# A change to a kernel

A Trainium2 kernel in Tile. Each change is traced through the code before it is run; then its result is given, and at the end why.

## The inputs

From the reference program:

~~~python
kernel_name = 'mk_flamingo_gated_d4_seqx_r8_4cd68b'
~~~

The reference program's inputs, by name, type and shape:

~~~text
x: float32 [16, 128, 128]
ctx_1024: float32 [16, 128, 128]
mask_1x1xSxS2_ik0: int32 [1, 1, 128, 128]
g_xattn: float32 [4]
g_ffn: float32 [4]
L0_ffn_Wr: float32 [128, 8]
L0_ffn_Wg: float32 [8, 128, 256]
L0_ffn_Wu: float32 [8, 128, 256]
L0_ffn_Wd: float32 [8, 256, 128]
L1_xattn_hW: float32 [128, 128]
L1_xattn_hb: float32 [128]
L1_xattn_cW: float32 [128, 128]
L1_xattn_cb: float32 [128]
L1_xattn_qW: float32 [128, 128]
L1_xattn_qb: float32 [128]
L1_xattn_kW: float32 [128, 128]
L1_xattn_kb: float32 [128]
L1_xattn_vW: float32 [128, 128]
L1_xattn_vb: float32 [128]
L1_xattn_oW: float32 [128, 128]
L1_xattn_ob: float32 [128]
L1_ffn_router_w: float32 [16, 128]
L1_ffn_bias: float32 [16]
L1_ffn_gate_w: float32 [16, 128, 128]
L1_ffn_up_w: float32 [16, 128, 128]
L1_ffn_down_w: float32 [16, 128, 128]
L1_ffn_sh_gate_w: float32 [128, 256]
L1_ffn_sh_up_w: float32 [128, 256]
L1_ffn_sh_down_w: float32 [256, 128]
L2_xattn_Wq: float32 [128, 128]
L2_xattn_bq: float32 [128]
L2_xattn_Wk: float32 [128, 128]
L2_xattn_bk: float32 [128]
L2_xattn_Wv: float32 [128, 128]
L2_xattn_bv: float32 [128]
L2_xattn_Wo: float32 [128, 128]
L2_xattn_bo: float32 [128]
L2_ffn_slot_init: float32 [64, 128]
L2_ffn_slot_scale: float32 [64, 1]
L2_ffn_w1: float32 [64, 256]
L2_ffn_b1: float32 [64]
L2_ffn_w2: float32 [64, 64]
L2_ffn_b2: float32 [64]
L2_ffn_gru_wih: float32 [384, 128]
L2_ffn_gru_whh: float32 [384, 128]
L2_ffn_gru_bih: float32 [384]
L2_ffn_gru_bhh: float32 [384]
L2_ffn_wv: float32 [128, 128]
L2_ffn_bv: float32 [128]
L2_ffn_wo: float32 [128, 128]
L2_ffn_bo: float32 [128]
L2_ffn_tau: float32 [1]
L3_xattn_w_q: float32 [128, 128]
L3_xattn_b_q: float32 [128]
L3_xattn_w_k: float32 [128, 128]
L3_xattn_b_k: float32 [128]
L3_xattn_w_v: float32 [128, 128]
L3_xattn_b_v: float32 [128]
L3_xattn_w_o: float32 [128, 128]
L3_xattn_b_o: float32 [128]
L3_ffn_gate_w: float32 [32, 128]
L3_ffn_gate_bias: float32 [32]
L3_ffn_w_gate: float32 [32, 64, 128]
L3_ffn_w_up: float32 [32, 64, 128]
L3_ffn_w_down: float32 [32, 128, 64]
L3_ffn_sh_gate: float32 [128, 128]
L3_ffn_sh_up: float32 [128, 128]
L3_ffn_sh_down: float32 [128, 128]
~~~

## The kernel

This version passes the check below. Parts that the changes do not touch are left out, as marked.

~~~python
from contextlib import ExitStack
import numpy as np
import concourse.bass as bass
import concourse.tile as tile
from concourse import mybir
from concourse._compat import with_exitstack
from concourse.masks import make_identity
F32 = mybir.dt.float32
BF16 = mybir.dt.bfloat16
I32 = mybir.dt.int32
AF = mybir.ActivationFunctionType
ALU = mybir.AluOpType
AX = mybir.AxisListType
P = 128
B = 16
GB = 4
NG = B // GB
GT = GB * P
D = 128
CH = 512
EPS = 1e-5
NH = 16
DK = 8
NSLOT = 64
LOWEST = -3.0e38
BIG = 2.0**100
PIECE = 1
LAG = 2
COLS = ["hb", "cb", "qb", "kb", "bq2", "bk2", "bq3", "bk3", "ihr", "ihz", "ihn", "hhr", "hhz", "hhn"]
ROWS = [
# ... lines 31 to 33 left out
NROWS = sum(n for _, n in ROWS)
CONSTS = [("hm", 4), ("up", 128), ("lt4", 16), ("lt8", 64), ("lt16", 256)]
NCONSTS = sum(n for _, n in CONSTS)
def offsets(pack):
    at, n = {}, 0
    for name, width in pack:
        at[name] = (n, width)
        n += width
    return at
@with_exitstack
def flamingo(ctx, tc, x_in, ctx_in, mask_in, w1, w2, w3, wslot, wsmall, slots, cols_in, rows_in, consts_in,
             gu0, dn0, gu1, dn1, gu3, dn3, out):
# ... lines 46 to 63 stand in the diff
        a = ap.unsqueeze(axis)
        shape = list(a.shape)
        shape[axis] = n
        return a.to_broadcast(shape)
    def mm(o, l, r, start=True, stop=True):
        nc.tensor.matmul(out=o, lhsT=l, rhs=r, start=start, stop=stop)
    def load(name, src, dtype=F32):
        t = const.tile(list(src.shape), dtype, tag=name, name=name)
# ... lines 72 to 92 stand in the diff
        return t
    def weights_by_head(name, src):
        t = blank(name, [P, 4, P])
        for n in range(2):
            for s in range(2):
                o = t[:, 2 * n + s, :].rearrange("p (i x) -> p i x", i=4)
                a = src[:, n * D + 64 * s:n * D + 64 * s + 64].rearrange("p (j i d) -> p j i d", j=2, i=4)
# ... lines 100 to 116 stand in the diff
    SL = load("slots", slots)
    W3, W3H = load("w3", w3[:, 2 * D:3 * D]), weights_by_head("w3h", w3)
# ... lines 119 to 125 stand in the diff
        return rows[:, at:at + n]
    def col(name):
        i = COLS.index(name)
        return cols[:, i:i + 1]
    def con(name):
        at, n = CON[name]
        return consts[:, at:at + n]
    ident = const.tile([P, P], F32, tag="ident", name="ident")
# ... lines 134 to 144 left out
    tgf = const.tile([P, 4], F32, tag="tgf", name="tgf")
    nc.scalar.activation(tgf[:], row("gf"), AF.Tanh)
    def gated_row(name, gate):
        t = const.tile([P, D], F32, tag="g" + name, name="g" + name)
        nc.vector.tensor_scalar(t[:], row(name), gate, None, ALU.mult)
        return t
    ob1 = gated_row("ob", tgx[:, 1:2])
# ... lines 152 to 191 stand in the diff
        n = o.shape[2]
        p = mm_tile()
        mm(p[:, :n], w, src)
        for j in range(2):
            nc.vector.tensor_scalar(o[:, j, :], p[:, :n], con("hm")[:, j:j + 1], hcol[f"{name}{s}{j}"], ALU.mult, ALU.add)
    def transpose_probs(p, np_, nk):
        pt = split(tr_tile())
        for j in range(4):
            nc.tensor.transpose(pt[:nk, j, :np_], p[:np_, j, :nk], ident[:np_, :np_])
        o = work.tile([P, 4, P], F32, tag="pts", name="pts", bufs=3)
        nc.any.tensor_copy(o[:nk, :, :np_], pt[:nk, :, :np_])
        return o
    def softmax_exp(s, n, scale):
        k = s.shape[2]
        mx = small.tile([P, 4], F32, tag="mx", name="mx")
        nc.vector.tensor_reduce(mx[:, :n], s, AX.X, ALU.max)
        e = work.tile([P, CH], F32, tag="se", name="se")
        e3 = e[:, :n * k].rearrange("p (n k) -> p n k", n=n)
        nc.vector.tensor_tensor(e3, s, bc(mx[:, :n], 2, k), ALU.subtract)
# ... lines 211 to 217 stand in the diff
        vj, vi = bc(v[:], 2, n), bc(v[:], 3, n)
        nc.vector.tensor_tensor(g4, vj, vi, ALU.is_gt)
        nc.vector.tensor_tensor(e4, vj, vi, ALU.is_equal)
        e3 = eq.rearrange("p (t k) -> p t k", t=GB)
        nc.gpsimd.tensor_tensor(e3, e3, bc(lt, 1, GB), ALU.mult)
# ... lines 223 to 238 stand in the diff
        p = split(mm_tile()[:, :GB * n])
        for t in range(GB):
# ... lines 241 to 267 stand in the diff
        pairs = small.tile([P, GB * ngrp, 6], F32, tag="pairs", name="pairs")
        nc.vector.tensor_tensor(pairs[:, :, 0:3], s3[:, :, 0:3], s3[:, :, 1:4], ALU.add)
        nc.vector.tensor_tensor(pairs[:, :, 3:5], s3[:, :, 0:2], s3[:, :, 2:4], ALU.add)
        nc.vector.tensor_tensor(pairs[:, :, 5:6], s3[:, :, 0:1], s3[:, :, 3:4], ALU.add)
        gs = small.tile([P, GB, ngrp], F32, tag="gs", name="gs")
        nc.vector.tensor_reduce(gs[:].rearrange("p t g -> p (t g)"), pairs[:], AX.X, ALU.max)
        gm = earlier_or_greater(gs, ngrp, lt, top_grp, "g" + tag)
        gf = small.tile([P, GB, ngrp], F32, tag="gf", name="gf")
        nc.vector.tensor_scalar(gf[:], gm[:], fill, fill, ALU.mult, ALU.subtract)
        m = small.tile([P, GB, n], F32, tag="m", name="m")
        m3 = m[:].rearrange("p t (g k) -> p (t g) k", g=ngrp)
        flat = lambda a: a[:].rearrange("p t g -> p (t g)")
        nc.vector.tensor_tensor(m3, s3, bc(flat(gm), 2, n // ngrp), ALU.mult)
        nc.vector.tensor_tensor(m3, m3, bc(flat(gf), 2, n // ngrp), ALU.add)
        if topk == 8:
            sel, _ = top8(m, n, tag)
        else:
# ... lines 285 to 296 stand in the diff
        if width >= P:
            sides = [(slice(0, P), rows_d[:])]
        else:
            two = rows_d[:].rearrange("(e s) t -> s e t", s=P // width)
            sides = [(slice(i * width, (i + 1) * width), two[i]) for i in range(P // width)]
# ... lines 302 to 373 stand in the diff
    own = blank("own", [P, 4, 32])
    for r in range(4):
        nc.gpsimd.memset(own[:, r, DK * r:DK * r + DK], 1.0)
    perm = work.tile([P, 2, P], F32, tag="pts", name="perm", bufs=3)
    nc.gpsimd.memset(perm[:], 0.0)
    for s in range(2):
# ... lines 380 to 383 left out
    at = COLS.index("bq2")
    pp = tr_tile()
# ... lines 386 to 398 left out
    def values(n, h0, nh, src, bias):
        o = vp[:, 0:n, 24:].rearrange("p t (h x) -> p t h x", h=NH)[:, :, h0:h0 + nh, 0:DK]
        shape = dict(t=n, h=nh)
        nc.vector.tensor_tensor(o, src.rearrange("p (t h d) -> p t h d", **shape),
                                bias.rearrange("p (t h d) -> p t h d", **shape), ALU.add)
    def value(rows, t, h):
        at = 24 + 32 * h - DK * (h % 4)
# ... lines 406 to 424 stand in the diff
        cT = const.tile([P, GT], F32, tag=f"cT{g}", name=f"cT{g}")
        nc.any.tensor_copy(cT[:], pt[:])
        CT.append(cT)
        xn = normed(g)
        ps = split(mm_tile())
        for t in range(GB):
            b = cT[:, t * P:(t + 1) * P]
            mm(ps[:, t, :], b, b)
        sm = work.tile([P, GB, P], F32, tag="pts", name="sm", bufs=3)
        nc.vector.tensor_tensor(sm[:], ps, bc(tri[:], 1, GB), ALU.mult)
        po = split(acc_tile())
        for t in range(GB):
            mm(po[:, t, :], sm[:, t, :], xn[:, t, :])
# ... lines 438 to 445 stand in the diff
        nc.vector.tensor_copy(l[:], p)
# ... lines 447 to 462 stand in the diff
        v = act.tile([P, GB, D], F32, tag="a3", name="v1")
        nc.vector.tensor_tensor(v[:], pv, bc(row("vb"), 1, GB), ALU.add)
        ps = split(mm_tile())
        for t in range(GB):
            b = slice(t * P, (t + 1) * P)
            mm(ps[:, t, :], qT[:, b], kT[:, b])
        e = softmax_exp(ps, GB, float(np.float32(1.0) / np.sqrt(np.float32(D))))
        pn = over_sum(e, P, "sm2", work)
        pts = transpose_probs(pn, P, P)
        po = acc_tile()
        for t in range(GB):
            mm(po[:, t * P:(t + 1) * P], v[:, t, :], pts[:, t, :])
        aT = act.tile([P, GT], F32, tag="oT", name="aT")
        nc.vector.tensor_tensor(aT[:], po[:], qT[:], ALU.add)
        py = split(mm_tile())
# ... lines 478 to 488 stand in the diff
    nc.vector.tensor_reduce(some[:], maskf[:], AX.X, ALU.max)
    anyr = const.tile([P, P], F32, tag="mscale", name="anyr")
    nc.vector.tensor_scalar(anyr[:], ones[:], some[:], None, ALU.mult)
    nc.vector.tensor_scalar(maskf[:], maskf[:], some[:], None, ALU.subtract)
    pp = tr_tile()
    mm(pp[:, 0:P], anyr[:], ident[:])
    someb = const.tile([P, P], F32, tag="mbias", name="someb")
    nc.vector.tensor_copy(someb[:], pp[:, 0:P])
    pp = tr_tile()
    nc.tensor.transpose(pp[:, 0:P], maskf[:], ident[:])
    mbT = const.tile([P, P], BF16, tag="mbT", name="mbT")
    nc.vector.tensor_scalar(mbT[:], pp[:, 0:P], BIG, None, ALU.mult)
    mb = const.tile([P, P], BF16, tag="mb", name="mb")
    nc.vector.tensor_scalar(mb[:], maskf[:], BIG, None, ALU.mult)
    identb = const.tile([P, P], BF16, tag="identb", name="identb")
    nc.vector.tensor_copy(identb[:], ident[:])
    bvr = const.tile([P, GB, D], F32, tag="bvr", name="bvr")
# ... lines 506 to 516 stand in the diff
            nc.vector.scalar_tensor_tensor(split(qT[:, s, :]), split(p), hcol[f"bq2{s}"], bc(someb[:], 1, GB),
                                           ALU.add, ALU.mult)
            keys_by_head(kTm[:, s], W2H[:, 2 + s, :], CT[g][:], "bk2", s)
        pv = mm_tile()
        for t in range(GB):
            mm(pv[:, t * P:(t + 1) * P], CT[g][:, t * P:(t + 1) * P], w(W2, 0))
        values(GB, 0, NH, pv[:], bvr)
        oT = act.tile([P, GT], F32, tag="oT", name="oT2")
        for t in range(GB):
# ... lines 526 to 537 left out
            pt = tr_tile()
# ... lines 539 to 542 left out
            for i in range(4):
                nc.tensor.matmul(out=split(ps[i]), lhsT=identb[:], rhs=bc(mbT[:], 1, 4), start=True, stop=False,
                                 skip_group_check=True)
            for s in range(2):
                for j in range(2):
                    for i in range(4):
# ... lines 549 to 559 stand in the diff
        for t in range(GB):
            mm(py[:, t, :], oT[:, t * P:(t + 1) * P], w(W2, 1))
        add_gated(g, py, tgx[:, 2:3])
    S = const.tile([NSLOT, D], F32, tag="S", name="S")
    nc.vector.tensor_scalar(S[:], SL[:, 0:D], SL[:, D:D + 1], None, ALU.mult)
    w2T, b1 = SL[:, D + 1:D + 1 + NSLOT], SL[:, D + 1 + NSLOT:D + 2 + NSLOT]
# ... lines 566 to 568 left out
    pp = mm_tile()
# ... lines 570 to 572 left out
    pp = mm_tile()
# ... lines 574 to 576 left out
    pp = tr_tile()
    nc.tensor.transpose(pp[:, :NSLOT], S[:], ident[:NSLOT, :NSLOT])
    hsT = const.tile([P, NSLOT], F32, tag="hsT", name="hsT")
    nc.vector.tensor_copy(hsT[:], pp[:, :NSLOT])
    pp = mm_tile()
    for i in range(3):
        mm(pp[:, i * NSLOT:(i + 1) * NSLOT], w(WS, 3 + i), hsT[:])
# ... lines 584 to 597 stand in the diff
        mm(ph[:NSLOT, :], w1a, xnT[:])
        hT = act.tile([NSLOT, GT], F32, tag="a0", name="hTs")
        nc.scalar.activation(hT[:], ph[:NSLOT, :], AF.Gelu, bias=c1[:])
# ... lines 601 to 611 stand in the diff
            mm(pi4[:, 0, t, :], xn[:, t, :], alpha[:, t, :])
            mm(pi4[:, 1, t, :], ones[:], alpha[:, t, :])
        wg = work.tile([P, 2, N4], F32, tag="se", name="wg")
        ws, giT = wg[:, 0, :], wg[:, 1, :]
        nc.vector.tensor_scalar(ws, pi[:, N4:], 1e-8, None, ALU.add)
        nc.vector.reciprocal(ws, ws)
        nc.vector.tensor_tensor(giT, pi[:, :N4], ws, ALU.mult)
        prz, pn = mm_tile(), mm_tile()
# ... lines 620 to 646 stand in the diff
            b = slice(t * P, (t + 1) * P)
            mm(po[:, b], sv[:, t, :], alT[:, b])
        oT = act.tile([P, GT], F32, tag="oT", name="oT")
        nc.any.tensor_copy(oT[:], po[:])
        py = split(mm_tile())
        for t in range(GB):
            mm(py[:, t, :], oT[:, t * P:(t + 1) * P], w(WS, 7))
        add_gated(g, py, tgf[:, 2:3])
    HALF = P // 2
    bv3r = const.tile([P, GB + 2, 64], F32, tag="bv3r", name="bv3r")
# ... lines 657 to 670 stand in the diff
        nc.scalar.activation(qa, p[:], AF.Identity, bias=hcol["bq30"])
        p = mm_tile()
        mm(p[:, :G2], W3H[:, 1, :], xnT[:, 0:GT:2])
        nc.scalar.activation(qb, p[:, :G2], AF.Identity, bias=hcol["bq31"])
        keys_by_head(ka, W3H[:, 2, :], CT[g][:], "bk3", 0)
        keys_by_head(kb, W3H[:, 3, :], even, "bk3", 1)
# ... lines 677 to 683 left out
        oa = act.tile([P, 2, P], F32, tag="oT", name="oa3")
        ob = act.tile([P, 2, HALF], F32, tag="a0", name="ob3")
        for p in range(2):
# ... lines 687 to 695 left out
            pt = tr_tile()
# ... lines 697 to 699 left out
            nc.vector.tensor_tensor(qa[:, pb], pt[:, 0:2 * P], qa[:, pb], ALU.add)
            ps = [mm_tile() for _ in range(4)]
            for u in range(2):
                b = slice((2 * p + u) * P, (2 * p + u + 1) * P)
                for j in range(2):
                    for i in range(4):
# ... lines 706 to 716 stand in the diff
        for p in range(2):
            for u in range(2):
                b = slice((2 * p + u) * HALF, (2 * p + u + 1) * HALF)
                for i in range(4):
                    rr = slice(32 * i, 32 * i + 32)
                    nc.tensor.matmul(out=ps[i][u * HALF:(u + 1) * HALF, p], lhsT=qb[rr, b], rhs=kb[rr, :, b],
# ... lines 723 to 725 left out
        pt = tr_tile()
# ... lines 727 to 729 left out
        ps = [mm_tile()[:, 0:G2].rearrange("p (a k) -> p a k", a=4) for _ in range(4)]
        for p in range(2):
            for j in range(2):
                for u in range(2):
                    b = slice((2 * p + u) * HALF, (2 * p + u + 1) * HALF)
                    for i in range(4):
# ... lines 736 to 748 stand in the diff
        pz = [mm_tile() for _ in range(2)]
        for p in range(2):
            at = slice(p * HALF, (p + 1) * HALF)
            mm(pz[p][:, 0:P], ob[at].rearrange("p u q -> p (u q)"), WO3[at, 1, :])
        z = act.tile([P, 2, D], F32, tag="a1", name="z3")
# ... lines 754 to 780 stand in the diff
    def gate_up(gate, up, more=None):
        parts = []
        for c in range(0, gate.shape[1], CH):
            parts += [gate[:, c:c + CH], up[:, c:c + CH]]
        return cat(parts + list(more or ()))
    def down(*parts):
        a = np.concatenate(parts, axis=0)
        return np.ascontiguousarray(a.reshape(-1, P, D).transpose(1, 0, 2))
# ... lines 789 to 801 left out
    cols = [x1("hb"), x1("cb"), x1("qb"), x1("kb"), x2("bq"), x2("bk"), x3("b_q"), x3("b_k")]
    cols += list(s("gru_bih").reshape(3, D)) + list(s("gru_bhh").reshape(3, D))
    a["cols"] = np.ascontiguousarray(np.stack(cols, axis=1))
    rows = [f("g_xattn"), f("g_ffn"), s("tau"), f("L1_ffn_bias"), f("L3_ffn_gate_bias"), s("b2")]
# ... lines 806 to 808 left out
    up = np.zeros((P, P), np.float32)
    for q in range(P):
        at = max((q + 0.5) * 0.5 - 0.5, 0.0)
# ... lines 812 to 814 left out
    lt = [np.tile(np.tri(n, k=-1, dtype=np.float32).reshape(1, -1), (P, 1)) for n in (4, 8, 16)]
# ... lines 816 to 824 left out
def kernel(**inputs):
# ... lines 826 to 829 left out
    for name, a in _arrays(inputs).items():
        arrays[f"in_{name}"] = np.ascontiguousarray(a)
        args.append(nc.dram_tensor(f"in_{name}", a.shape, mybir.dt.from_np(a.dtype), kind="ExternalInput").ap())
# ... lines 833 to 840 left out
~~~

## The check

Each version is built for the chip and then run in the instruction-level simulator with its race detector on. The run must end, and the outputs must be finite and agree with the reference within bounds. A version can fail by a data race, a semaphore race, a deadlock, NaN or inf, wrong values, a read of memory that it has not written, or a refusal by the build. The simulator fills memory that was never written with NaN and refuses most reads of bytes that still belong to an earlier tile. Tile gives a tile its slot at its first write; tiles of one tag take their slots in the order in which the code first writes them, while other ready work may be reordered; a deadlock over slots is found when the kernel is built. The race detector takes semaphore waits and drains, with what follows from them, as order. Queue order serves between TensorE's matmuls and transposes, except in the row-tile case below; on another engine it does not order a compute instruction's write after an earlier compute instruction's read, whatever the distance. It also counts as data races, when nothing orders them, two engines on one PSUM bank and 32-partition quadrant, reads included; two matmuls from different row tiles of one tiling mode into one bank and quadrant; and two Pool instructions in which different Q7 cores both read or both write the same 16 partitions, the cores being counted from each operand's start partition. A wait on an engine's compute instruction covers its earlier compute instructions. Most reads of SBUF or PSUM bytes last written under another tensor's name are refused, padding included.

## Change 1, to the kernel above

~~~diff
--- before.py
+++ after.py
@@ -46,18 +46,23 @@
     nc = tc.nc
     PSUM = bass.MemoryType.PSUM
     const = ctx.enter_context(tc.tile_pool(name="const", bufs=1))
-    wffn = ctx.enter_context(tc.tile_pool(name="wffn", bufs=1))
+    wffn = ctx.enter_context(tc.tile_pool(name="wffn", bufs=4))
     act = ctx.enter_context(tc.tile_pool(name="act", bufs=2))
     work = ctx.enter_context(tc.tile_pool(name="work", bufs=2))
     small = ctx.enter_context(tc.tile_pool(name="small", bufs=2))
-    ps_mm = ctx.enter_context(tc.tile_pool(name="ps_mm", bufs=6, space=PSUM))
-    ps_acc = ctx.enter_context(tc.tile_pool(name="ps_acc", bufs=2, space=PSUM))
+    ps_mm = ctx.enter_context(tc.tile_pool(name="ps_mm", bufs=4, space=PSUM))
+    ps_one = ctx.enter_context(tc.tile_pool(name="ps_one", bufs=1, space=PSUM))
+    side = ["m"]
+    def tag_of(name):
+        return name + side[0]
+    def one_bank(tag):
+        return ps_one.tile([P, CH], F32, tag=tag, name=tag)
     def mm_tile():
-        return ps_mm.tile([P, CH], F32, tag="mm", name="mm")
+        return one_bank("pu") if side[0] == "x" else ps_mm.tile([P, CH], F32, tag="mm", name="mm")
     def tr_tile():
-        return ps_mm.tile([P, CH], F32, tag="mm", name="tr")
+        return one_bank("pg") if side[0] == "x" else ps_mm.tile([P, CH], F32, tag="mm", name="tr")
     def acc_tile():
-        return ps_acc.tile([P, CH], F32, tag="acc", name="acc")
+        return one_bank("acc" if side[0] == "x" else "po")
     def split(ap, n=GB):
         return ap.rearrange("p (t d) -> p t d", t=n)
     def bc(ap, axis, n):
@@ -72,21 +77,21 @@
         nc.sync.dma_start(t[:], src)
         return t
     X, C = [], []
-    for g in range(NG):
+    def load_group(g):
         xg = const.tile([P, GB, D], F32, tag=f"x{g}", name=f"x{g}")
         nc.sync.dma_start(xg[:], x_in[g * GB:(g + 1) * GB].rearrange("b s d -> s b d"))
         X.append(xg)
         cg = act.tile([P, GB, D], F32, tag="oT", name="cg")
         nc.sync.dma_start(cg[:], ctx_in[g * GB:(g + 1) * GB].rearrange("b s d -> s b d"))
         C.append(cg)
-        if g == 0:
-            rows = const.tile([P, NROWS], F32, tag="rows", name="rows")
-            nc.sync.dma_start(rows[:], rows_in.to_broadcast([P, NROWS]))
-            consts = load("consts", consts_in)
-            wsm = load("wsmall", wsmall)
-            cols = load("cols", cols_in)
-            at = dict(offsets(CONSTS))["up"][0]
-            nc.sync.dma_start(consts[P // 2:, at:at + P], consts_in[:P // 2, at:at + P])
+    load_group(0)
+    rows = const.tile([P, NROWS], F32, tag="rows", name="rows")
+    nc.sync.dma_start(rows[:], rows_in.to_broadcast([P, NROWS]))
+    consts = load("consts", consts_in)
+    wsm = load("wsmall", wsmall)
+    cols = load("cols", cols_in)
+    at = dict(offsets(CONSTS))["up"][0]
+    nc.sync.dma_start(consts[P // 2:, at:at + P], consts_in[:P // 2, at:at + P])
     def blank(name, shape):
         t = const.tile(shape, F32, tag=name, name=name)
         nc.gpsimd.memset(t[:], 0.0)
@@ -100,17 +105,27 @@
                 for j in range(2):
                     nc.sync.dma_start(o[:, :, DK * j:DK * j + DK], a[:, j])
         return t
-    def load_ffn(name, gu, dn):
-        tg = wffn.tile(list(gu.shape), F32, tag="gu", name="gu" + name)
-        td = wffn.tile(list(dn.shape), F32, tag="dn", name="dn" + name)
-        half = gu.shape[1] // 2
-        nc.sync.dma_start(tg[:, :half], gu[:, :half])
-        nc.sync.dma_start(tg[:, half:], gu[:, half:])
-        nc.sync.dma_start(td[:], dn)
-        return tg, td
-    GU0, DN0 = load_ffn("0", gu0, dn0)
+    def load_ffn(name, gu, dn, nk, shared):
+        parts, where = [], []
+        routed = nk - shared
+        if shared:
+            t = wffn.tile([P, shared, 3, P], F32, tag="ws", name="ws" + name, bufs=1)
+            for a in range(2):
+                nc.sync.dma_start(t[:, :, a], gu[:, (2 * routed + a * shared) * P:(2 * routed + (a + 1) * shared) * P]
+                                  .rearrange("p (k f) -> p k f", f=P))
+            nc.sync.dma_start(t[:, :, 2], dn[:, routed:])
+            where += [(t[:, k], routed + k) for k in range(shared)]
+        for k0 in range(0, routed, 4):
+            t = wffn.tile([P, 3, CH], F32, tag="wq", name="wq" + name)
+            nc.sync.dma_start(t[:, 0:2], gu[:, 2 * k0 * P:2 * (k0 + 4) * P].rearrange("p (a f) -> p a f", a=2))
+            nc.sync.dma_start(t[:, 2], dn[:, k0:k0 + 4].rearrange("p k d -> p (k d)"))
+            where += [(t[:, :, k * P:(k + 1) * P], k0 + k) for k in range(4)]
+        return where
+    load_group(1)
+    FW = {0: load_ffn("0", gu0, dn0, 16, 0)}
     W1 = load("w1", w1)
-    GU1, DN1 = load_ffn("1", gu1, dn1)
+    for g in range(2, NG):
+        load_group(g)
     mask_i = load("mask", mask_in, I32)
     W2, W2H = load("w2", w2[:, 2 * D:]), weights_by_head("w2h", w2)
     WS = load("wslot", wslot)
@@ -119,7 +134,6 @@
     WO3 = const.tile([P, 2, D], F32, tag="wo3", name="wo3")
     for u in range(2):
         nc.sync.dma_start(WO3[u * P // 2:(u + 1) * P // 2], w3[:, 3 * D:].rearrange("(s p) d -> p s d", s=2))
-    GU3, DN3 = load_ffn("3", gu3, dn3)
     ROW, CON = offsets(ROWS), offsets(CONSTS)
     def row(name):
         at, n = ROW[name]
@@ -152,40 +166,40 @@
     ob2 = gated_row("bo2", tgx[:, 2:3])
     obs = gated_row("bos", tgf[:, 2:3])
     ob3 = gated_row("bo3", tgx[:, 3:4])
-    def transposed(src, tag, pool):
+    def transposed(src, tag, pool, bufs):
         pt = tr_tile()
         for t in range(GB):
             nc.tensor.transpose(pt[:, t * P:(t + 1) * P], src[:, t, :], ident[:])
-        o = pool.tile([P, GT], F32, tag=tag, name=tag)
+        o = pool.tile([P, GT], F32, tag=tag, name=tag, bufs=bufs)
         nc.any.tensor_copy(o[:], pt[:])
         return o
     def normed(g):
         x = X[g]
-        st = small.tile([P, GB, 6], F32, tag="st", name="st")
-        mv = small.tile([P, GB, 2], F32, tag="mv", name="mv")
+        st = small.tile([P, GB, 6], F32, tag=tag_of("st"), name="st")
+        mv = small.tile([P, GB, 2], F32, tag=tag_of("mv"), name="mv")
         for t in range(GB):
             nc.vector.bn_stats(st[:, t, :], x[:, t, :])
         for t in range(GB):
             nc.vector.bn_aggr(mv[:, t, :], st[:, t, :])
-        ve = small.tile([P, GB], F32, tag="ve", name="ve")
+        ve = small.tile([P, GB], F32, tag=tag_of("ve"), name="ve")
         nc.vector.tensor_scalar(ve[:], mv[:, :, 1], EPS, None, ALU.add)
-        rs = small.tile([P, GB], F32, tag="rs", name="rs")
+        rs = small.tile([P, GB], F32, tag=tag_of("rs"), name="rs")
         nc.gpsimd.tensor_tensor(rs[:], ve[:], neghalf[:], ALU.pow)
-        xn = act.tile([P, GB, D], F32, tag="xn", name="xn")
+        xn = act.tile([P, GB, D], F32, tag=tag_of("xn"), name="xn", bufs=1 if side[0] == "x" else 2)
         for t in range(GB):
             nc.vector.tensor_scalar(xn[:, t, :], x[:, t, :], mv[:, t, 0:1], rs[:, t:t + 1], ALU.subtract, ALU.mult)
         return xn
     def normed_T(g):
         xn = normed(g)
-        return xn, transposed(xn, "xnT", xnT_pool)
+        return xn, transposed(xn, tag_of("xnT"), act, 2 if side[0] == "x" else 1)
     def add_gated(g, y, gate):
         nc.vector.scalar_tensor_tensor(X[g][:], y, gate, X[g][:], ALU.mult, ALU.add)
     def add_row(g, r):
         nc.gpsimd.tensor_tensor(X[g][:], X[g][:], bc(r[:], 1, GB), ALU.add)
-    def linear_T(w, src, tag, bias):
+    def linear_T(w, src, tag, bias, bufs=None):
         p = mm_tile()
         mm(p[:], w, src[:])
-        o = act.tile([P, GT], F32, tag=tag, name=tag)
+        o = act.tile([P, GT], F32, tag=tag, name=tag, bufs=bufs)
         nc.scalar.activation(o[:], p[:], AF.Identity, bias=bias)
         return o
     def keys_by_head(o, w, src, name, s):
@@ -211,7 +225,7 @@
         nc.scalar.activation(e3, e3, AF.Exp, scale=scale)
         return e3
     def earlier_or_greater(v, n, lt, k, tag):
-        both = act.tile([P, 2, GB * n * n], F32, tag="kTm", name="rank_in")
+        both = act.tile([P, 2, GB * n * n], F32, tag="rank_in", name="rank_in", bufs=1)
         gt, eq = both[:, 0, :], both[:, 1, :]
         g4 = gt.rearrange("p (t i j) -> p t i j", t=GB, i=n)
         e4 = eq.rearrange("p (t i j) -> p t i j", t=GB, i=n)
@@ -223,16 +237,16 @@
         nc.gpsimd.tensor_tensor(gt, gt, eq, ALU.add)
         rank = small.tile([P, GB, n], F32, tag="rank", name="rank")
         nc.vector.tensor_reduce(rank[:], g4, AX.X, ALU.add)
-        sel = small.tile([P, GB, n], F32, tag="sel", name="sel")
+        sel = small.tile([P, GB, n], F32, tag=tag_of("sel"), name="sel", bufs=2 if side[0] == "x" else 1)
         nc.vector.tensor_scalar(sel[:], rank[:], float(k), None, ALU.is_lt)
         return sel
     def top8(v, n, tag):
-        m8 = small.tile([P, GB, 8], F32, tag="m8", name="m8")
-        rep = small.tile([P, GB, n], F32, tag="rep", name="rep")
+        m8 = small.tile([P, GB, 8], F32, tag=tag_of("m8"), name="m8")
+        rep = small.tile([P, GB, n], F32, tag=tag_of("rep"), name="rep", bufs=2 if side[0] == "x" else 1)
         for t in range(GB):
             nc.vector.max(out=m8[:, t, :], in_=v[:, t, :])
             nc.vector.match_replace(out=rep[:, t, :], in_to_replace=m8[:, t, :], in_values=v[:, t, :], imm_value=LOWEST)
-        sel = small.tile([P, GB, n], F32, tag="sel", name="sel")
+        sel = small.tile([P, GB, n], F32, tag=tag_of("sel"), name="sel", bufs=2 if side[0] == "x" else 1)
         nc.vector.tensor_tensor(sel[:], rep[:], v[:], ALU.not_equal)
         return sel, m8
     def logits_of(xnT, w, n):
@@ -241,27 +255,28 @@
             mm(p[:, t, :], xnT[:, t * P:(t + 1) * P], w)
         return p
     def over_sum(v, n, tag, pool, eps=None, times=None):
-        s = small.tile([P, GB], F32, tag="sum", name="sum")
+        s = small.tile([P, GB], F32, tag=tag_of("sum"), name="sum")
         nc.vector.tensor_reduce(s[:], v[:], AX.X, ALU.add)
         if eps is not None:
             nc.vector.tensor_scalar(s[:], s[:], eps, None, ALU.add)
-        r = small.tile([P, GB], F32, tag="rsum", name="rsum")
+        r = small.tile([P, GB], F32, tag=tag_of("rsum"), name="rsum")
         nc.vector.reciprocal(r[:], s[:])
         if times is not None:
             nc.vector.tensor_scalar(r[:], r[:], times, None, ALU.mult)
-        o = pool.tile([P, GB, n], F32, tag=tag, name=tag)
+        o = pool.tile([P, GB, n], F32, tag=tag, name=tag, bufs=1 if tag == "combs" else 2)
         nc.vector.tensor_tensor(o[:], v[:], bc(r[:], 2, n), ALU.mult)
         return o
-    def softmax_selected(l, top, sel, n, tag, pool):
-        e = small.tile([P, GB, n], F32, tag="sme", name="sme")
+    def softmax_selected(l, top, sel, n, tag):
+        e = small.tile([P, GB, n], F32, tag=tag_of("sme"), name="sme", bufs=2 if side[0] == "x" else 1)
         nc.vector.tensor_tensor(e[:], l[:], bc(top, 2, n), ALU.subtract)
         nc.scalar.activation(e[:], e[:], AF.Exp)
         nc.vector.tensor_tensor(e[:], e[:], sel[:], ALU.mult)
-        return over_sum(e, n, "combs" if pool is act else "comb", pool)
-    def grouped_route(xnT, w, bias, n, ngrp, top_grp, lt, fill, topk, tag):
+        return over_sum(e, n, "combs" if side[0] == "m" else "comb", act)
+    def grouped_route(xnT, w, bias, n, ngrp, top_grp, lt, fill, topk, tag, times):
         p = logits_of(xnT, w, n)
         sc = small.tile([P, GB, n], F32, tag="sc", name="sc")
-        nc.scalar.activation(sc[:], p, AF.Sigmoid)
+        nc.scalar.activation(sc[:], p, AF.Tanh, scale=0.5)
+        nc.vector.tensor_scalar(sc[:], sc[:], 0.5, 0.5, ALU.mult, ALU.add)
         s = small.tile([P, GB, n], F32, tag="s", name="s")
         nc.vector.tensor_tensor(s[:], sc[:], bc(bias, 1, GB), ALU.add)
         s3 = s[:].rearrange("p t (g k) -> p (t g) k", g=ngrp)
@@ -285,12 +300,12 @@
             sel = earlier_or_greater(m, n, con("lt16"), topk, tag)
         tw = small.tile([P, GB, n], F32, tag="tw", name="tw")
         nc.vector.tensor_tensor(tw[:], sc[:], sel[:], ALU.mult)
-        return over_sum(tw, n, "comb", xnT_pool, eps=1e-20, times=2.5)
-    def spread(comb, ne, width):
+        return over_sum(tw, n, "comb", act, eps=1e-20, times=times)
+    def spread(comb, ne, width, tag):
         pt = tr_tile()
         for t in range(GB):
             nc.tensor.transpose(pt[:ne, t * P:(t + 1) * P], comb[:, t, :], ident[:])
-        cT = work.tile([ne, GT], F32, tag="se", name="combT")
+        cT = work.tile([ne, GT], F32, tag="yT", name="combT", bufs=1)
         nc.any.tensor_copy(cT[:], pt[:ne, :])
         rows_d = dram.tile([ne, GT], F32, tag="combD", name="combD")
         nc.sync.dma_start(rows_d[:], cT[:])
@@ -302,72 +317,65 @@
         out = []
         n = sides[0][1].shape[0]
         for e0 in range(0, n, PIECE):
-            cb = bcast.tile([P, PIECE, GT], F32, tag="cb", name="cb")
+            cb = bcast.tile([P, PIECE, GT], F32, tag=tag, name="cb")
             for part, src in sides:
                 k = part.stop - part.start
                 nc.sync.dma_start(cb[part], src[e0:e0 + PIECE].unsqueeze(0).to_broadcast([k, PIECE, GT]))
             out.append(cb)
         return out
-    chain = []
-    def in_turn(ins):
+    def in_turn(chain, ins):
         if chain:
             tc.add_manual_dep(ins.ins, chain[-1].name,
                               mybir.DependencyInfo(mybir.DependencyClass.NoSync, mybir.DependencyReason.DATA),
                               reason="in_turn")
         chain[:] = [ins.ins]
-    def ffn(todo, GU, DN, ne, width, shared, gate, done=None):
-        nk = (ne * width + shared) // P
+    def ffn(g, xnT, cbs, FW, ne, width, gate, tanh, wide, halfway):
         routed = ne * width // P
         per = max(width // P, 1)
-        def columns(k):
+        chain, behind = [], []
+        nk = len(FW)
+        def down():
+            n, w, h = behind.pop(0)
+            in_turn(chain, nc.tensor.matmul(out=acc[:], lhsT=w[:, 2], rhs=h[:], start=n == 0, stop=n == nk - 1))
+        acc = acc_tile()
+        for n, (w, k) in enumerate(FW):
+            if n == nk // 2 and halfway is not None:
+                halfway()
+            if wide and n % 2:
+                pg, pu = (ps_mm.tile([P, CH], F32, tag="mm", name="mm") for _ in range(2))
+            else:
+                pg, pu = one_bank("pg"), one_bank("pu")
+            in_turn(chain, nc.tensor.matmul(out=pg[:], lhsT=w[:, 0], rhs=xnT[:], start=True, stop=True))
+            in_turn(chain, nc.tensor.matmul(out=pu[:], lhsT=w[:, 1], rhs=xnT[:], start=True, stop=True))
+            sg = work.tile([P, CH], F32, tag="sg", name="sg", bufs=3)
+            h = work.tile([P, CH], F32, tag="h", name="h", bufs=3)
+            if tanh:
+                nc.scalar.activation(sg[:], pg[:], AF.Tanh, scale=0.5)
+                nc.vector.scalar_tensor_tensor(sg[:], sg[:], 1.0, pg[:], ALU.add, ALU.mult)
+            else:
+                nc.scalar.activation(sg[:], pg[:], AF.Silu)
+            if tanh and k >= routed:
+                nc.vector.scalar_tensor_tensor(h[:], sg[:], 0.5, pu[:], ALU.mult, ALU.mult)
+            else:
+                nc.vector.tensor_tensor(h[:], sg[:], pu[:], ALU.mult)
             if k < routed:
-                at = 2 * CH * (k // 4) + P * (k % 4)
-                return at, at + CH
-            at = 2 * ne * width + P * (k - routed)
-            return at, at + shared
-        def finish(g, acc):
-            yT = work.tile([P, GT], F32, tag="sm2", name="yT")
-            nc.any.tensor_copy(yT[:], acc[:])
-            pt = split(tr_tile())
-            for t in range(GB):
-                nc.tensor.transpose(pt[:, t, :], yT[:, t * P:(t + 1) * P], ident[:])
-            add_gated(g, pt, gate)
-            if done is not None:
-                done(g)
-        chain.clear()
-        behind = []
-        def down():
-            g, k, h, acc = behind.pop(0)
-            in_turn(nc.tensor.matmul(out=acc[:], lhsT=DN[:, k, :], rhs=h[:], start=k == 0, stop=k == nk - 1))
-            if k == nk - 1:
-                finish(g, acc)
-        cbs = {0: spread(todo[0][1], ne, width)}
-        for g, (xnT, _) in enumerate(todo):
-            acc = acc_tile()
-            for k in range(nk):
-                if k == nk // 2 and g + 1 < len(todo):
-                    cbs[g + 1] = spread(todo[g + 1][1], ne, width)
-                ag, au = columns(k)
-                pg, pu = mm_tile(), mm_tile()
-                in_turn(nc.tensor.matmul(out=pg[:], lhsT=GU[:, ag:ag + P], rhs=xnT[:], start=True, stop=True))
-                in_turn(nc.tensor.matmul(out=pu[:], lhsT=GU[:, au:au + P], rhs=xnT[:], start=True, stop=True))
-                sg = work.tile([P, CH], F32, tag="sg", name="sg", bufs=3)
-                nc.scalar.activation(sg[:], pg[:], AF.Silu)
-                h = work.tile([P, CH], F32, tag="h", name="h", bufs=3)
-                nc.vector.tensor_tensor(h[:], sg[:], pu[:], ALU.mult)
-                if k < routed:
-                    e = k // per
-                    hw = work.tile([P, CH], F32, tag="hT", name="hw", bufs=3)
-                    nc.gpsimd.tensor_tensor(hw[:], h[:], cbs[g][e // PIECE][:, e % PIECE, :], ALU.mult)
-                    h = hw
-                behind.append((g, k, h, acc))
-                if len(behind) > LAG:
-                    down()
+                e = k // per
+                hw = work.tile([P, CH], F32, tag="hT", name="hw", bufs=3)
+                nc.gpsimd.tensor_tensor(hw[:], h[:], cbs[e // PIECE][:, e % PIECE, :], ALU.mult)
+                h = hw
+            behind.append((n, w, h))
+            if len(behind) > LAG:
+                down()
         while behind:
             down()
+        yT = work.tile([P, GT], F32, tag="yT", name="yT", bufs=1)
+        nc.any.tensor_copy(yT[:], acc[:])
+        pt = split(tr_tile())
+        for t in range(GB):
+            nc.tensor.transpose(pt[:, t, :], yT[:, t * P:(t + 1) * P], ident[:])
+        add_gated(g, pt, gate)
     dram = ctx.enter_context(tc.tile_pool(name="dram", bufs=4, space=bass.MemoryType.DRAM))
     bcast = ctx.enter_context(tc.tile_pool(name="bcast", bufs=7))
-    xnT_pool = ctx.enter_context(tc.tile_pool(name="xnT", bufs=NG))
     VB = 24 + NH * 32
     vp = blank("vp", [P, GB, VB])
     mp = blank("mp", [P, 8, P])
@@ -406,19 +414,19 @@
         return vp[rows, t, at:at + 32]
     def maxima(mp, i, src, n, k):
         nc.vector.tensor_reduce(mp[:, 0:n, 32 * i + 16:32 * i + 18], src, AX.X, ALU.max)
-    def weighted(heads, r, first, last):
-        for po, jj, vcols, pts, rows in heads:
-            in_turn(nc.tensor.matmul(out=po[32 * jj:32 * jj + 32, 0, :], lhsT=vcols, rhs=pts, start=first, stop=last,
+    def weighted(chain, heads, r, first, last):
+        for po, jj, vcols, pts, rows, new in heads:
+            in_turn(chain, nc.tensor.matmul(out=po[32 * jj:32 * jj + 32, 0, :], lhsT=vcols, rhs=pts, start=first and new, stop=last,
                                      skip_group_check=True))
-        for po, jj, vcols, pts, rows in heads:
-            in_turn(nc.tensor.matmul(out=po[32 * jj:32 * jj + 32, 1, :], lhsT=own[rows, r, :], rhs=pts, start=False,
+        for po, jj, vcols, pts, rows, new in heads:
+            in_turn(chain, nc.tensor.matmul(out=po[32 * jj:32 * jj + 32, 1, :], lhsT=own[rows, r, :], rhs=pts, start=False,
                                      stop=last, skip_group_check=True))
     def over_weights(o, po, n):
         rc = work.tile([P, P], F32, tag="rcw", name="rcw")
         nc.vector.reciprocal(rc[:, :n], po[:, 1, :])
         nc.vector.tensor_tensor(o, po[:, 0, :], rc[:, :n], ALU.mult)
     CT = []
-    for g in range(NG):
+    def linear_attention(g):
         pt = tr_tile()
         for t in range(GB):
             nc.tensor.transpose(pt[:, t * P:(t + 1) * P], C[g][:, t, :], ident[:])
@@ -438,8 +446,7 @@
         y = work.tile([P, GB, D], F32, tag="se", name="y0")
         nc.vector.tensor_tensor(y[:], po, xn[:], ALU.add)
         add_gated(g, y[:], tgx[:, 0:1])
-    todo = []
-    for g in range(NG):
+    def route_0(g):
         _, xnT = normed_T(g)
         p = logits_of(xnT, wsm[:, 0:8], 8)
         l = small.tile([P, GB, 8], F32, tag="l0", name="l0")
@@ -447,16 +454,15 @@
         sel = earlier_or_greater(l, 8, con("lt8"), 2, "0")
         top = small.tile([P, GB], F32, tag="top0", name="top0")
         nc.vector.tensor_reduce(top[:], l[:], AX.X, ALU.max)
-        todo.append((xnT, softmax_selected(l, top[:], sel, 8, "0", xnT_pool)))
-    ffn(todo, GU0, DN0, 8, 256, 0, tgf[:, 0:1])
+        return xnT, spread(softmax_selected(l, top[:], sel, 8, "0"), 8, 256, "cb")
     w = lambda W, i: W[:, i * D:(i + 1) * D]
-    for g in range(NG):
+    def attention_1(g):
         _, xnT = normed_T(g)
         add_row(g, ob1)
         hT = linear_T(w(W1, 0), xnT, "a0", bias=col("hb"))
         cfT = linear_T(w(W1, 1), CT[g], "a1", bias=col("cb"))
         qT = linear_T(w(W1, 2), hT, "qT", bias=col("qb"))
-        kT = linear_T(w(W1, 3), cfT, "kTm", bias=col("kb"))
+        kT = linear_T(w(W1, 3), cfT, "kTm", bias=col("kb"), bufs=1)
         pv = split(mm_tile())
         for t in range(GB):
             mm(pv[:, t, :], cfT[:, t * P:(t + 1) * P], w(W1, 4))
@@ -478,11 +484,10 @@
         for t in range(GB):
             mm(py[:, t, :], aT[:, t * P:(t + 1) * P], w(W1, 5))
         add_gated(g, py, tgx[:, 1:2])
-    todo = []
-    for g in range(NG):
+    def route_1(g):
         _, xnT = normed_T(g)
-        todo.append((xnT, grouped_route(xnT, wsm[:, 8:24], row("r1b"), 16, 4, 2, con("lt4"), 1.0, 4, "1")))
-    ffn(todo, GU1, DN1, 16, 128, 256, tgf[:, 1:2])
+        comb = grouped_route(xnT, wsm[:, 8:24], row("r1b"), 16, 4, 2, con("lt4"), 1.0, 4, "1", 1.25)
+        return xnT, spread(comb, 16, 128, "cb")
     maskf = const.tile([P, P], F32, tag="maskf", name="maskf")
     nc.vector.tensor_scalar(maskf[:], mask_i[:], 0.0, None, ALU.not_equal)
     some = const.tile([P, 1], F32, tag="some", name="some")
@@ -506,11 +511,11 @@
     nc.vector.tensor_copy(bvr[:], bc(row("bv2"), 1, GB))
     bvr = bvr[:].rearrange("p t d -> p (t d)")
     scale8 = float(np.float32(1.0 / np.sqrt(DK)))
-    for g in range(NG):
+    def attention_2(g):
         _, xnT = normed_T(g)
         add_row(g, ob2)
         qT = act.tile([P, 2, GT], F32, tag="qT", name="qT2")
-        kTm = act.tile([P, 2, 2, GT], F32, tag="kTm", name="kTm2")
+        kTm = act.tile([P, 2, 2, GT], F32, tag="kTm", name="kTm2", bufs=1)
         for s in range(2):
             p = mm_tile()
             mm(p[:], W2H[:, s, :], xnT[:])
@@ -549,11 +554,12 @@
                         rr = slice(32 * i, 32 * i + 32)
                         nc.tensor.matmul(out=split(ps[i])[:, 2 * s + j, :], lhsT=kTm[rr, s, j, b], rhs=qT[rr, s, b],
                                          start=False, stop=True, skip_group_check=True)
-            po = ps_acc.tile([P, CH], F32, tag="acc", name="po")[:, 0:2 * P].rearrange("p (i q) -> p i q", i=2)
+            po = acc_tile()[:, 0:2 * P].rearrange("p (i q) -> p i q", i=2)
+            chain = []
             for i in range(4):
                 pts = work.tile([P, 4, P], F32, tag="pts", name="pts", bufs=3)
                 nc.scalar.activation(pts[:], split(ps[i]), AF.Exp, scale=scale8)
-                weighted([(po, jj, value(slice(0, P), t, 4 * jj + i), pts[:, jj, :], slice(0, P)) for jj in range(4)],
+                weighted(chain, [(po, jj, value(slice(0, P), t, 4 * jj + i), pts[:, jj, :], slice(0, P), True) for jj in range(4)],
                          i, i == 0, i == 3)
             over_weights(oT[:, b], po, P)
         py = split(mm_tile())
@@ -584,14 +590,16 @@
     gh = const.tile([P, 3, NSLOT], F32, tag="gh", name="gh")
     for i, (one, two) in enumerate((("ihr", "hhr"), ("ihz", "hhz"))):
         nc.vector.tensor_scalar(gh[:, i, :], pp[:, i * NSLOT:(i + 1) * NSLOT], col(one), col(two), ALU.add, ALU.add)
-    nc.vector.tensor_scalar(gh[:, 2, :], pp[:, 2 * NSLOT:3 * NSLOT], col("hhn"), None, ALU.add)
+    nc.vector.tensor_scalar(gh[:, 2, :], pp[:, 2 * NSLOT:3 * NSLOT], col("hhn"), 0.5, ALU.add, ALU.mult)
     rtau = const.tile([P, 1], F32, tag="rtau", name="rtau")
     nc.vector.tensor_scalar(rtau[:], row("tau"), -1.0, None, ALU.mult)
     nc.vector.tensor_tensor(rtau[:], rtau[:], row("tau"), ALU.max)
     nc.vector.tensor_scalar(rtau[:], rtau[:], 0.1, None, ALU.add)
     nc.vector.reciprocal(rtau[:], rtau[:])
+    hsTh = const.tile([P, NSLOT], F32, tag="hsTh", name="hsTh")
+    nc.vector.tensor_scalar(hsTh[:], hsT[:], 0.5, None, ALU.mult)
     N4 = GB * NSLOT
-    for g in range(NG):
+    def slots_2(g):
         xn, xnT = normed_T(g)
         add_row(g, obs)
         ph = mm_tile()
@@ -601,11 +609,11 @@
         pl = split(mm_tile()[:, :N4])
         for t in range(GB):
             mm(pl[:, t, :], hT[:, t * P:(t + 1) * P], w2T)
-        l = small.tile([P, GB, NSLOT], F32, tag="ls", name="ls")
+        l = small.tile([P, GB, NSLOT], F32, tag="ls", name="ls", bufs=1)
         nc.vector.tensor_tensor(l[:], pl, bc(row("b2"), 1, GB), ALU.add)
         nc.vector.tensor_scalar(l[:], l[:], rtau[:], None, ALU.mult)
         sel, m8 = top8(l, NSLOT, "s")
-        alpha = softmax_selected(l, m8[:, :, 0], sel, NSLOT, "s", act)
+        alpha = softmax_selected(l, m8[:, :, 0], sel, NSLOT, "s")
         pi = mm_tile()
         pi4 = pi[:].rearrange("p (i t s) -> p i t s", i=2, t=GB)
         for t in range(GB):
@@ -620,27 +628,27 @@
         for i in range(2):
             mm(prz[:, i * N4:(i + 1) * N4], w(WS, i), giT)
         mm(pn[:, :N4], w(WS, 2), giT)
-        rz = work.tile([P, 2 * N4], F32, tag="sg", name="rz", bufs=3)
+        rz = work.tile([P, 2 * N4], F32, tag="sm2", name="rz")
         nc.vector.tensor_tensor(rz[:].rearrange("p (i t s) -> p i t s", i=2, t=GB),
                                 prz[:].rearrange("p (i t s) -> p i t s", i=2, t=GB), bc(gh[:, 0:2, :], 2, GB), ALU.add)
-        nc.scalar.activation(rz[:], rz[:], AF.Sigmoid)
+        nc.scalar.activation(rz[:], rz[:], AF.Tanh, scale=0.5)
         ns = work.tile([P, 2, N4], F32, tag="sm2", name="ns")
         n, sn = ns[:, 0, :], ns[:, 1, :]
-        nc.gpsimd.tensor_tensor(split(n), split(rz[:, :N4]), bc(gh[:, 2, :], 1, GB), ALU.mult)
+        nc.vector.scalar_tensor_tensor(split(n), split(rz[:, :N4]), 1.0, bc(gh[:, 2, :], 1, GB), ALU.add, ALU.mult)
         nc.vector.scalar_tensor_tensor(n, pn[:, :N4], col("ihn"), n, ALU.add, ALU.add)
         nc.scalar.activation(n, n, AF.Tanh)
-        nc.gpsimd.tensor_tensor(split(sn), bc(hsT[:], 1, GB), split(n), ALU.subtract)
-        nc.gpsimd.tensor_tensor(sn, sn, rz[:, N4:], ALU.mult)
+        nc.vector.scalar_tensor_tensor(split(sn), split(n), -0.5, bc(hsTh[:], 1, GB), ALU.mult, ALU.add)
+        nc.vector.scalar_tensor_tensor(sn, rz[:, N4:], 1.0, sn, ALU.add, ALU.mult)
         nc.gpsimd.tensor_tensor(sn, sn, n, ALU.add)
         pv = split(mm_tile())
         for t in range(GB):
             mm(pv[:NSLOT, t, :], sn[:, t * NSLOT:(t + 1) * NSLOT], w(WS, 6))
-        sv = work.tile([NSLOT, GB, D], F32, tag="h", name="sv", bufs=3)
+        sv = act.tile([NSLOT, GB, D], F32, tag="a1", name="sv")
         nc.vector.tensor_tensor(sv[:], pv[:NSLOT], bc(row("bvs")[:NSLOT], 1, GB), ALU.add)
         pt = tr_tile()
         for t in range(GB):
             nc.tensor.transpose(pt[:NSLOT, t * P:(t + 1) * P], alpha[:, t, :], ident[:])
-        alT = work.tile([NSLOT, GT], F32, tag="hT", name="alT", bufs=3)
+        alT = act.tile([NSLOT, GT], F32, tag="a3", name="alT")
         nc.any.tensor_copy(alT[:], pt[:NSLOT, :])
         po = acc_tile()
         for t in range(GB):
@@ -657,14 +665,14 @@
     nc.vector.tensor_copy(bv3r[:, 0:GB], bc(row("bv3")[:, 0:64], 1, GB))
     nc.vector.tensor_copy(bv3r[:, GB:], bc(row("bv3")[:, 64:128], 1, 2))
     bv3r = bv3r[:].rearrange("p t d -> p (t d)")
-    for g in range(NG):
+    def attention_3(g):
         _, xnT = normed_T(g)
         add_row(g, ob3)
         even = CT[g][:, 0:GT:2]
         G2 = GT // 2
         qT = act.tile([P, 3 * G2], F32, tag="qT", name="qT3")
         qa, qb = qT[:, 0:GT], qT[:, GT:]
-        kTm = act.tile([P, 2, 3 * G2], F32, tag="kTm", name="kTm3")
+        kTm = act.tile([P, 2, 3 * G2], F32, tag="kTm", name="kTm3", bufs=1)
         ka, kb = kTm[:, :, 0:GT], kTm[:, :, GT:]
         p = mm_tile()
         mm(p[:], W3H[:, 0, :], xnT[:])
@@ -706,11 +714,12 @@
                         rr = slice(32 * i, 32 * i + 32)
                         nc.tensor.matmul(out=split(ps[i])[:, 2 * u + j, :], lhsT=ka[rr, j, b], rhs=qa[rr, b],
                                          start=True, stop=True)
-            po = ps_acc.tile([P, CH], F32, tag="acc", name="po")[:, 0:2 * P].rearrange("p (i q) -> p i q", i=2)
+            po = acc_tile()[:, 0:2 * P].rearrange("p (i q) -> p i q", i=2)
+            chain = []
             for i in range(4):
                 pts = work.tile([P, 4, P], F32, tag="pts", name="pts", bufs=3)
                 nc.scalar.activation(pts[:], split(ps[i]), AF.Exp, scale=scale8)
-                weighted([(po, jj, value(slice(0, P), 2 * p + jj // 2, 4 * (jj % 2) + i), pts[:, jj, :], slice(0, P))
+                weighted(chain, [(po, jj, value(slice(0, P), 2 * p + jj // 2, 4 * (jj % 2) + i), pts[:, jj, :], slice(0, P), True)
                           for jj in range(4)], i, i == 0, i == 3)
             over_weights(oa[:, p, :], po, P)
         ps = [mm_tile()[:, 0:G2].rearrange("p (p2 j k) -> p p2 j k", p2=2, j=2) for _ in range(4)]
@@ -736,13 +745,14 @@
                         rr = slice(32 * i, 32 * i + 32)
                         nc.tensor.matmul(out=ps[i][u * HALF:(u + 1) * HALF, 2 * p + j, :], lhsT=kb[rr, j, b],
                                          rhs=qb[rr, b], start=True, stop=True)
-        po = [ps_acc.tile([P, CH], F32, tag="acc", name="po")[:, 0:P].rearrange("p (i q) -> p i q", i=2)
-              for _ in range(2)]
+        two = acc_tile()[:, 0:2 * P].rearrange("p (u i q) -> p u i q", u=2, i=2)
+        po = [two[:, u] for u in range(2)]
+        chain = []
         for i in range(4):
             pts = work.tile([P, 4, P], F32, tag="pts", name="pts", bufs=3)
             nc.scalar.activation(pts[:, :, 0:HALF], ps[i], AF.Exp, scale=scale8)
             sides = [slice(u * HALF, (u + 1) * HALF) for u in range(2)]
-            weighted([(po[u], jj, value(sides[u], jj // 2, 8 + 4 * (jj % 2) + i), pts[sides[u], jj, 0:HALF], sides[u])
+            weighted(chain, [(po[u], jj, value(sides[u], jj // 2, 8 + 4 * (jj % 2) + i), pts[sides[u], jj, 0:HALF], sides[u], u == 0)
                       for jj in range(4) for u in range(2)], i, i == 0, i == 3)
         for u in range(2):
             over_weights(ob[:, u, :], po[u], HALF)
@@ -754,27 +764,58 @@
         for p in range(2):
             nc.any.tensor_copy(z[:, p, :], pz[p][:, 0:P])
         py = [mm_tile()[:, 0:2 * P].rearrange("p (p2 d) -> p p2 d", p2=2) for _ in range(2)]
-        chain.clear()
+        chain = []
         for p in range(2):
             for u in range(2):
                 at = slice(u * HALF, (u + 1) * HALF)
-                in_turn(nc.tensor.matmul(out=py[u][:, p, :], lhsT=oa[at, p, :], rhs=WO3[at, 0, :], start=p == 0,
+                in_turn(chain, nc.tensor.matmul(out=py[u][:, p, :], lhsT=oa[at, p, :], rhs=WO3[at, 0, :], start=p == 0,
                                          stop=False, skip_group_check=True))
         for p in range(2):
             for u in range(2):
                 at = slice(u * HALF, (u + 1) * HALF)
-                in_turn(nc.tensor.matmul(out=py[u][:, p, :], lhsT=con("up")[at, :], rhs=z[at, p, :], start=False,
+                in_turn(chain, nc.tensor.matmul(out=py[u][:, p, :], lhsT=con("up")[at, :], rhs=z[at, p, :], start=False,
                                          stop=True, skip_group_check=True))
-        chain.clear()
         xv = X[g][:].rearrange("p (p2 u) d -> p p2 u d", u=2)
         for u in range(2):
             nc.vector.scalar_tensor_tensor(xv[:, :, u, :], py[u], tgx[:, 3:4], xv[:, :, u, :], ALU.mult, ALU.add)
-    todo = []
+    def route_3(g):
+        _, xnT = normed_T(g)
+        times = 1.25 if g == 0 else 2.5
+        comb = grouped_route(xnT, wsm[:, 24:56], row("r3b"), 32, 8, 4, con("lt8"), 0.0, 8, "3", times)
+        return xnT, spread(comb, 32, 64, "cb")
+    routed = {}
+    def route(layer, g):
+        if g == NG:
+            layer, g = {0: 1, 1: 3, 3: None}[layer], 0
+        if layer is None:
+            return
+        if (layer, g) == (1, 0):
+            FW[1] = load_ffn("1", gu1, dn1, 18, 2)
+        if (layer, g) == (3, 0):
+            FW[3] = load_ffn("3", gu3, dn3, 17, 1)
+        routed[layer, g] = {0: route_0, 1: route_1, 3: route_3}[layer](g)
+    def experts(layer, g, **how):
+        ne, width, gate = {0: (8, 256, tgf[:, 0:1]), 1: (16, 128, tgf[:, 1:2]), 3: (32, 64, tgf[:, 3:4])}[layer]
+        side[0] = "x"
+        ffn(g, *routed.pop((layer, g)), FW[layer], ne, width, gate, halfway=lambda: route(layer, g + 1), **how)
+        side[0] = "m"
+    linear_attention(0)
+    side[0] = "x"
+    route(0, 0)
+    side[0] = "m"
+    for g in range(1, NG):
+        linear_attention(g)
     for g in range(NG):
-        _, xnT = normed_T(g)
-        todo.append((xnT, grouped_route(xnT, wsm[:, 24:56], row("r3b"), 32, 8, 4, con("lt8"), 0.0, 8, "3")))
-    ffn(todo, GU3, DN3, 32, 64, 128, tgf[:, 3:4],
-        lambda g: nc.sync.dma_start(out[g * GB:(g + 1) * GB].rearrange("b s d -> s b d"), X[g][:]))
+        experts(0, g, tanh=False, wide=False)
+        attention_1(g)
+    for g in range(NG):
+        experts(1, g, tanh=True, wide=False)
+        attention_2(g)
+        slots_2(g)
+        attention_3(g)
+    for g in range(NG):
+        experts(3, g, tanh=g == 0, wide=g > 0)
+        nc.sync.dma_start(out[g * GB:(g + 1) * GB].rearrange("b s d -> s b d"), X[g][:])
 def _arrays(i):
     f = lambda name: np.asarray(i[name])
     cat = lambda parts: np.ascontiguousarray(np.concatenate(parts, axis=1))
~~~

### Trace

1. The hunks, in order.
- PSUM: `ps_mm` 6 to 4 slots, `ps_acc` replaced by `ps_one` with tags `pu`, `pg`, `acc`, `po`; `wffn` gets 4 slots.
- Loads: `load_group`; `load_ffn` writes tags `ws` (1 slot) and `wq` (4 slots).
- `normed`, `top8`, `over_sum`, `softmax_selected`: tags per side, several with `bufs=1`; `rank_in` is new.
- `grouped_route`: Sigmoid through Tanh, `times` passed in; `combT` moves to `yT` (1 slot).
- `ffn` handles one group and calls `halfway`.
- `weighted` takes `chain` and `new`.
- Group loops become functions; `kTm` gets 1 slot.
- `slots_2`: gates through Tanh, `rz` to `sm2`, `sv` to `a1`, `alT` to `a3`.
- `attention_3`: the two half-size `po` become halves of one tile.
- A new driver interleaves experts and attention.

2. PSUM and SBUF space. PSUM takes 4 + 1 + 1 + 1 + 1 = 8 banks, all there are. Weights per partition: before, `gu` 36·128·4 = 18 KiB and `dn` 9 KiB; after, `wq` 4·6 KiB = 24 KiB and `ws` 3 KiB, again 27 KiB. The `xnT` pool (8 KiB plus `comb`) goes; `xnTx` 4, `xnTm` 2, `xnx` 2 and `yT` 2 KiB come. `kTm` falls from 16 to 8 KiB and `rank_in` adds 2·1024·4 = 8 KiB. `NROWS` is left out, so the total cannot be formed.

3. Do the new tags deadlock?
- `wq`: layer 0 has 4 tiles in 4 slots. `FW[1]` is loaded in the `halfway` of `experts(0, 3)` at n = 8. Its first tile needs the slot of k = 0..3, whose downs were written at n = 2..5. The third and fourth need n = 8..15 of group 3, whose `cb` tiles were written during `experts(0, 2)`.
- `cb`, 7 slots: layer 0 makes 8 tiles per group, layers 1 and 3 make 16 (`n` = 16 after the split in two sides). The eighth waits for the reader of the first, in the same group's `ffn`, which needs only earlier tiles. The next group's tiles follow in tag order as these are released.
- `pg`/`pu` on side x: the router's transpose and logits at `halfway` take a bank and give it back after a copy. The router for layer 1 group 0 reads `X[0]` after `attention_1(0)`, written earlier in the code.
- `oT`: `cg` of groups 2 and 3 waits for the transposes in `linear_attention(0)` and `(1)`, which do not need those loads.
- `mm`, 4 slots: `ps = [mm_tile() for _ in range(4)]` fills them; a `pt = tr_tile()` that the last accesses of all four `ps` wait for would lock. The lines of those blocks are left out.
- `sm2`: `rz` and `ns` are live together, 2 tiles in 2 slots.
No cycle appears in the printed lines, provided a waiting DMA is placed by the scheduler after its release.

4. Weight slices. `gate_up` lays 512 gate columns beside 512 up columns; `gu[:, 2*k0*P : 2*(k0+4)*P]` is 0..1024 for k0 = 0 and 3072..4096 for k0 = 12, matching the old `columns`. Layer 1 shared: a = 0 gives 4096..4352, a = 1 gives 4352..4608, the old `at` and `at + shared`. `w[:, 0]`, `w[:, 1]`, `w[:, 2]` are [128, 128] in both tile kinds. Shared entries come first, and `start=n == 0, stop=n == nk - 1` follow the order of issue, so the sum is whole.

5. Tanh algebra. `(tanh(g/2) + 1)·g` is 2·silu(g). Routed chunks are halved by `times` 1.25, shared ones by the `0.5`. Layer 1 is all `tanh=True` with 1.25; layer 3 pairs g = 0 with 1.25 and Silu with 2.5. In `slots_2`, (t_r + 1)·0.5·gh = r·gh, and (t_z + 1)·0.5·(hs − n) = z·(hs − n). `hsTh` is written before the driver runs. Each new VectorE instruction has at most one PSUM input (`pg` or `pu`). Both `sg` instructions read `pg` from two engines, but the second depends on `sg`, which orders them. The values agree up to table error.

6. `weighted` in `attention_2` and the full-size part of `attention_3`. All heads have `rows` = 0..127, one row tile; `jj` selects quadrant 32·jj. `new` is True, so the flags are unchanged. With `po` in one slot, the next `t` waits for `over_weights`. Nothing conflicts there.

7. The written-bits in the half-size part. `two` covers columns 0..255 of one bank: u = 0 has 0..63 and 64..127, u = 1 has 128..191 and 192..255. For i = 0, head (jj, u = 0) has `start` true and clears the bank on quadrant jj; head (jj, u = 1) has `start` false, finds its bits clear and overwrites, if it lands second. The Trainium skill, "PSUM — Partial Sum Buffer", gives this idiom for groups in disjoint columns. The arithmetic would hold.

8. Which row tile does each of those matmuls use? `sides[0]` is partitions 0..63 and `sides[1]` is 64..127. Both `value(sides[u], ...)` and `pts[sides[u], jj, 0:HALF]` start there, with K = 64, M = 32. The Trainium skill, "TensorE: Matmul & The Clock Gate", takes the row position from the operands' start partition, so u = 0 is row 0 and u = 1 is row 64, in one tiling mode.

9. Run the list `for jj in range(4) for u in range(2)` at i = 0. Matmul 1: row 0, `po[0][0:32, 0, :]`, bank of `po`, quadrant 0. Matmul 2: row 64, `po[1][0:32, 0, :]`, same bank, quadrant 0. The pair repeats for jj = 1..3, in the `own[rows, r, :]` loop, and up to i = 3. Before the change, `for _ in range(2)` gave each u its own tile and bank.

10. Does anything order matmul 1 and matmul 2? `in_turn` adds a `NoSync` edge, which fixes issue order without a semaphore. The two share the same `pts` wait and write disjoint columns, so no data dependency lies between them. The PSUM page states that different row tiles cannot access one bank at the same time and that disjoint columns still collide. The check excludes queue order across row tiles, and Tile gives two TensorE instructions only queue order. The pair is an unordered bank conflict on every schedule.

11. The remaining row-tiled blocks: `ps[i]` per 32-row tile, `pz[p]` and `py[u]` each keep their own `mm_tile()`, so their banks stay apart.

12. Weighing. A build refusal for SBUF space or a slot deadlock in the unprinted attention lines would come earlier, but neither is shown. The conflict of steps 9 and 10 is certain once `attention_3(0)` runs, and nothing before it shows NaN or a stale read. The run should stop with a data race on the `po` bank.

Verdict before the run: it fails with a data race (chance of passing: 4 in 100).

### Result

The version failed with a data race.

~~~text
PsumBankConflict: PSUM bank conflict (core 0): PE WRITE(po_3123) and the earlier PE WRITE(po_3123) both use PSUM bank 4, partitions 0-31, and nothing orders them: the earlier instruction is PE instruction #1097 and engine PE is only synchronized with PE instructions through #1092. PSUM collision: two Tensor Engine matmuls from different row tiles (stationary operands at SBUF partitions 0 and 64, tiling mode 64x32) write the same PSUM bank quadrant (partitions 0-31 and 0-31) without ordering. The PE array runs different row tiles of one tiling mode concurrently; on trn2 this is NRT error 1004 (PSUM_COLLISION) at 4 or more fp32 columns per matmul and silently wrong sums at 1-2 columns.
Prior Instruction I-3126 :  PE Matmult wait:S[Activation_49]>=190 out=[dt.float32@po_3123_set:[[512, 32], [1, 64]]] in=[dt.float32@pts_3124_set:[[512, 64], [1, 64]], dt.float32@vp_177_set+280:[[2144, 64], [1, 32]]] start_tensor_calc=True stop_tensor_calc=False tile_size=(64, 32) tile_position=(0, 0) 
Current Instruction I-3127 :  PE Matmult out=[dt.float32@po_3123_set+128:[[512, 32], [1, 64]]] in=[dt.float32@pts_3124_set+32768:[[512, 64], [1, 64]], dt.float32@vp_177_set+137496:[[2144, 64], [1, 32]]] start_tensor_calc=False stop_tensor_calc=False tile_size=(64, 32) tile_position=(64, 0) 
~~~

## Trying a fix

Steps 8 to 10 found this fault: I-3126 and I-3127 are `po[0]` and `po[1]` at `jj` = 0, stationary rows 0 and 64, both in bank 4, quadrant 0. Each `u` needs its own bank, and `po[1]` then needs its own first-matmul `start`.

~~~diff
--- before.py
+++ after.py
@@ -746,6 +746,5 @@
                         nc.tensor.matmul(out=ps[i][u * HALF:(u + 1) * HALF, 2 * p + j, :], lhsT=kb[rr, j, b],
                                          rhs=qb[rr, b], start=True, stop=True)
-        two = acc_tile()[:, 0:2 * P].rearrange("p (u i q) -> p u i q", u=2, i=2)
-        po = [two[:, u] for u in range(2)]
+        po = [a[:, 0:P].rearrange("p (i q) -> p i q", i=2) for a in (acc_tile(), mm_tile())]
         chain = []
         for i in range(4):
@@ -753,5 +752,5 @@
             nc.scalar.activation(pts[:, :, 0:HALF], ps[i], AF.Exp, scale=scale8)
             sides = [slice(u * HALF, (u + 1) * HALF) for u in range(2)]
-            weighted(chain, [(po[u], jj, value(sides[u], jj // 2, 8 + 4 * (jj % 2) + i), pts[sides[u], jj, 0:HALF], sides[u], u == 0)
+            weighted(chain, [(po[u], jj, value(sides[u], jj // 2, 8 + 4 * (jj % 2) + i), pts[sides[u], jj, 0:HALF], sides[u], True)
                       for jj in range(4) for u in range(2)], i, i == 0, i == 3)
         for u in range(2):
~~~

Row 0 now writes the `po` bank and row 64 an `mm` bank. PSUM stays at eight banks. The four `ps` tiles fill `mm`, but `ps[0]` is free after its Exp at i = 0, which the first `po[1]` matmul needs anyway, so no slot cycle forms. Both banks start with `start` true at i = 0. What remains is a hidden fault later, in the layer 3 experts or in the values. Chance of passing: 86 in 100.

The patched version passed the check.

The run confirms the forecast: with the two halves of the half-size part in separate banks, the layer 3 experts and the output values passed too (not run on a chip). The patch cures the fault and keeps the change's other parts. It gives up the merge of the two `po` tiles, and `po[1]` now holds an `mm` slot until `over_weights` has read it. `new` is now True at every printed call of `weighted`, so it decides nothing.

## Why change 1 failed

The rule comes from the message and from the Trainium skill, "PSUM — Partial Sum Buffer": matmuls from different row tiles of one tiling mode may not write one bank and quadrant without synchronization, even in disjoint columns. Before the change, `for _ in range(2)` protected these lines with one tile per `u`. A chip would be harmed too: at 64 fp32 columns per matmul, the skill page and the message both give error 1004 (not run on a chip).

The trace in hindsight. The verdict was right, and steps 8 to 10 decided it. One detail of step 3 is wrong without bearing on the verdict: only layer 3 (width 64) is split in two sides, while layer 1 (width 128) takes the `width >= P` branch and has `n` = 16 from its 16 experts.

Step 2 left the SBUF total open, and step 3 rested on left-out lines for the four `mm` slots. The failing version was built and ran to I-3127, so space sufficed and no slot deadlock arose. Step 7's shared-bank arithmetic was not run to an output. The algebra of step 5 is untouched by the repair, and the patched version passed with it. The trace named no second fault, and none showed.

To carry over. When a change merges two PSUM tiles into one to save a bank, list the SBUF start partitions of the operands of every matmul that writes it. Different row tiles of one tiling mode that write the same quadrant need separate banks, unless a wait or a drain orders them; disjoint columns, start flags and a `NoSync` edge do not separate them.
